# A change to a kernel

A Trainium2 kernel in raw Bass. Each change is traced through the code before it is run; then its result is given, and at the end why.

## The inputs

From the reference program:

~~~python
kernel_name = 'mk_metaformer_d1_conv_nhwc256_r4_10b186'
~~~

The reference program's inputs, by name, type and shape:

~~~text
x: float32 [32, 16, 16, 64]
L0_conv_w_q: float32 [1, 1, 64, 256]
L0_conv_w_k: float32 [1, 1, 64, 256]
L0_conv_w_v: float32 [1, 1, 64, 256]
L0_conv_w_local: float32 [3, 3, 256, 256]
L0_conv_b_local: float32 [256]
L0_conv_w_out: float32 [1, 1, 256, 64]
L0_conv_b_out: float32 [64]
L0_ffn_Wg: float32 [64, 8]
L0_ffn_bg: float32 [8]
L0_ffn_W1: float32 [8, 64, 256]
L0_ffn_b1: float32 [8, 256]
L0_ffn_W2: float32 [8, 256, 64]
L0_ffn_b2: float32 [8, 64]
~~~

## The kernel

This version passes the check below. Parts that the changes do not touch are left out, as marked.

~~~python
import numpy as np
import concourse.bass as bass
from concourse import mybir
from contextlib import ExitStack
F32 = mybir.dt.float32
F16 = mybir.dt.float16
U32 = mybir.dt.uint32
ACT = mybir.ActivationFunctionType
ALU = mybir.AluOpType
AX = mybir.AxisListType
B, HI, WI, C = 32, 16, 16, 64
HEADS, DK, WSZ = 8, 32, 8
HC = HEADS * DK
E, HID = 8, 256
P = 128
WT = WSZ * WSZ
NT = B * HI * WI // P
TG = 4
NG = NT // TG
GT = TG * P
IG = GT // (HI * WI)
PAIRS = HEADS // 2
EP = E // 2
TAPS = 9
PADW = WI + 2
CH = E * HID // P
EPS_C, EPS_T = 1e-6, 1e-5
SCALE = DK ** -0.5
XS = 16.0
WS = 16.0
def at(g, per, extra):
    i, off = g
    static = off * per + extra
    return static if i is None else i * (2 * per) + static
def sh(g, d):
    return (g[0], g[1] + d)
def real(g):
    return g[0] is not None or 0 <= g[1] < NG
def is_step(g, s):
    return g[0] is None and g[1] == s
def tile(g, u):
    return sh(g, u // TG), u % TG
def idx(g, per, extra=0):
    return at(g, per, extra)
def wait(eng, sem, value):
    if isinstance(value, int) and value <= 0:
        return
    eng.wait_ge(sem, value)
def steps(eng, body, first, last):
    for s in range(first, 4):
        body((None, s))
    with eng.Fori(2, NG // 2 - 1) as i:
        body((i, 0))
        body((i, 1))
    for s in range(NG - 2, last + 1):
        body((None, s))
def expert(c):
    return 2 * (c // 4) + c % 2, (c % 4) // 2
N2 = NT - 4 * TG
WARM = 18
TP = (TAPS + 1) // 2
QT = NT // 4
LOADS = (0, QT // 2, QT, 2 * QT, 3 * QT, NT)
GATE = 21
def program(nc, x, w_q, w_k, w_v, w_local, b_local, w_out, b_out, wg, bg, w1, b1, w2, b2, out):
    ctx = ExitStack()
    with ctx:
        def sb(name, shape, dt=F32):
            return ctx.enter_context(nc.sbuf_tensor(name, shape, dt))
        def sem(name):
            return ctx.enter_context(nc.semaphore(name))
        ident = sb("ident", [P, P])
        ident16 = sb("ident16", [P, P], F16)
        iota8 = sb("iota8", [P, E])
        sel = sb("sel", [2 * E, EP, P], F16)
        wq_sb = sb("wq_sb", [C, HC])
        wk_sb = sb("wk_sb", [C, HC])
        wv_sb = sb("wv_sb", [C, HC])
        wqT = sb("wqT", [DK, HEADS, 2, C])
        wkT = sb("wkT", [DK, HEADS, C])
        wvTh = sb("wvTh", [DK, HEADS, C])
        wvT = sb("wvT", [P, 2, C])
        wloc = sb("wloc", [P, 2, TAPS, HC])
        wo_sb = sb("wo_sb", [P, 2, C])
        wo_h = sb("wo_h", [DK, HEADS, C])
        vl = sb("vl", [P, TP, HC])
        vlT = sb("vlT", [P, TP, 2, P])
# ... lines 88 to 90 left out
        bg_sb = sb("bg_sb", [P, E])
        g32 = sb("g32", [P, HEADS * C])
        g_hi = sb("g_hi", [P, HEADS * C], F16)
        g_lo = sb("g_lo", [P, HEADS * C], F16)
        cv32 = sb("cv32", [C, TAPS * C])
# ... lines 96 to 111 left out
        xn = sb("xn", [P, 2, TG, 2, C])
        hl = sb("hl", [P, 2, TG, 2, C], F16)
        xsp = sb("xsp", [P, 2, IG, PADW, PADW], F16)
        bd = sb("bd", [P, 2, TG * 2, 2, WT])
        bt = sb("bt", [P, 2, TG * 2, P])
        aa = sb("aa", [P, 2, PAIRS, GT])
        sc = sb("sc", [P, 2, HEADS, WT])
        pe_ = sb("pe_", [P, 2, HEADS, WT])
        pn = sb("pn", [P, 2, HEADS * WT])
# ... lines 121 to 123 left out
        rs = sb("rs", [P, 2, HEADS])
# ... lines 125 to 145 left out
        banks = [ctx.enter_context(nc.psum_tensor(f"bank{i}", [P, 512], F32)) for i in range(8)]
# ... lines 147 to 153 left out
        idn = sem("idn")
# ... lines 155 to 185 left out
        bd_ready = sem("bd_ready")
        a_done = sem("a_done")
        a_ready = sem("a_ready")
        bt_done = sem("bt_done")
        bt_ready = sem("bt_ready")
        dots_done = sem("dots_done")
        mx_ready = sem("mx_ready")
# ... lines 193 to 195 left out
        rs_ready = sem("rs_ready")
        pn_ready = sem("pn_ready")
        pt_done = sem("pt_done")
        pt_ready = sem("pt_ready")
        z_done = sem("z_done")
        z_ready = sem("z_ready")
        conv_done = sem("conv_done")
        att_done = sem("att_done")
        y_ready = sem("y_ready")
        yt_done = sem("yt_done")
        x1_ready = sem("x1_ready")
        half_ready = sem("half_ready")
        st1_ready = sem("st1_ready")
        st_ready = sem("st_ready")
        xt2_done = sem("xt2_done")
        xs2_ready = sem("xs2_ready")
        gate_done = sem("gate_done")
        gate_step = sem("gate_step")
        tanh_ready = sem("tanh_ready")
        wt_done = sem("wt_done")
        wt_ready = sem("wt_ready")
        wb_done = sem("wb_done")
        wb_ready = sem("wb_ready")
        h_done = sem("h_done")
        gelu_ready = sem("gelu_ready")
        ffn2_done = sem("ffn2_done")
        yw_ready = sem("yw_ready")
        acc_ready = sem("acc_ready")
        f_done = sem("f_done")
        o_step = sem("o_step")
        out_ready = sem("out_ready")
        stored = [sem(f"stored{i}") for i in range(2)]
        block = ctx.enter_context(nc.Block())
        x_tiles = x.rearrange("(t p) d -> p t d", p=P)
        out_tiles = out.rearrange("(t p) d -> p t d", p=P)
        dots = [banks[0], banks[1]]
        ptb, zb = banks[2], banks[3]
        attb = banks[4]
        BTA, BTB, X16, XT32, A0, A1, YT, A2, A3 = range(9)
        turn = [banks[5 + k % 3] for k in range(9)]
        a_turn = (A0, A1, A2, A3)
        hidb = [banks[i] for i in range(4)]
        outb = [banks[4], banks[5]]
        ring = [banks[6], banks[7]]
        vlb = [banks[4], banks[3], banks[4]]
        vltb = [banks[3], banks[4], banks[3]]
        def w1_part(u):
            return slice(u * E * HID // 4, (u + 1) * E * HID // 4)
        def half(bank):
            return bank[:, 0:256].bitcast(F16)
        @block.sync
        def _(sp):
            def load_x(k):
                tiles = slice(LOADS[k], LOADS[k + 1])
                sp.dma_start(x_sb[:, tiles, :], x_tiles[:, tiles, :]).then_inc(xl[k], 16)
# ... lines 251 to 258 left out
            for k in range(2):
                sp.dma_start(rows[22:23, k * C:(k + 1) * C], b_out.unsqueeze(0)).then_inc(rows_in, 16)
            for k in range(2):
                sp.dma_start(wloc[:, k], w_local.rearrange("a b i o -> i (a b) o")[k * P:(k + 1) * P]).then_inc(wlocs, 16)
            for k in range(2, len(LOADS) - 1):
                load_x(k)
            sp.dma_start(bg_sb[:], bg.unsqueeze(0).broadcast_to([P, E])).then_inc(ffnw, 16)
            for h in range(2):
                sp.dma_start(wg_sb[h * C:(h + 1) * C, :], wg).then_inc(ffnw, 16)
# ... lines 268 to 273 left out
            def body(g):
                prv = sh(g, -1)
                if real(prv):
                    b = prv[1] % 2
                    wait(sp, out_ready, at(prv, 1, 1))
                    sp.dma_start(out_tiles[:, bass.ds(idx(prv, TG), TG), :], ob[:, b]).then_inc(stored[b], 16)
            steps(sp, body, 0, NG)
            for b in range(2):
                sp.wait_ge(stored[b], 16 * (NG // 2))
        @block.gpsimd
        def _(pool):
            nc.gpsimd.memset(ident[:], 0.0).then_inc(pself, 1)
            nc.gpsimd.iota(iota8[:], [[1, E]], base=0, channel_multiplier=0,
                           allow_small_or_imprecise_dtypes=True).then_inc(idn, 1)
            pool.wait_ge(pself, 1)
            nc.gpsimd.affine_select(out=ident[:], in_=ident[:], compare_op=ALU.not_equal, fill=1.0, base=0,
                                    pattern=[[-1, P]], channel_multiplier=1).then_inc(idn, 1)
            pool.wait_ge(idn, 2)
            nc.gpsimd.tensor_copy(ident16[:], ident[:]).then_inc(idn, 1)
            nc.gpsimd.memset(xsp[:], 0.0).then_inc(zeroed, 1)
            nc.gpsimd.memset(bd[:], 0.0).then_inc(zeroed, 1)
            def body(g):
                for u in range(TG):
                    t, v = tile(g, u)
                    if not real(t):
                        continue
                    wait(pool, rs_ready, at(t, TG, v + 1))
                    wait(pool, pt_done, at(t, TG, v - 1))
                    nc.gpsimd.tensor_tensor(pn[:, v % 2, :].rearrange("p (h j) -> p h j", h=HEADS), pe_[:, v % 2],
                                            rs[:, v % 2].unsqueeze(2).broadcast_to([P, HEADS, WT]),
                                            ALU.mult).then_inc(pn_ready, 1)
            steps(pool, body, 0, NG - 1)
            def experts(g):
                if not real(g):
                    return
                b = g[1] % 2
                wait(pool, f_done, at(g, 1, -1))
                wait(pool, yw_ready, at(g, EP, 2))
                nc.gpsimd.tensor_tensor(acc[:, b], yw[:, 0], yw[:, 1], ALU.add).then_inc(acc_ready, 1)
                for p in (2, 3):
                    wait(pool, yw_ready, at(g, EP, p + 1))
                    wait(pool, acc_ready, at(g, 3, p - 1))
                    nc.gpsimd.tensor_tensor(acc[:, b], acc[:, b], yw[:, p], ALU.add).then_inc(acc_ready, 1)
            steps(pool, experts, 0, NG - 1)
        @block.scalar
        def _(act):
            act.dma_start(wo_h[:], w_out[0, 0].rearrange("(h d) o -> d h o", d=DK)).then_inc(wout_in, 16)
            act.dma_start(wo_sb[:], w_out[0, 0].rearrange("(k i) o -> i k o", i=P)).then_inc(wout_in, 16)
            act.wait_ge(wT_done, 1)
            nc.scalar.copy(wqT[:], banks[0][0:DK, :].rearrange("p (h c) -> p h c", h=HEADS)
                           .unsqueeze(2).broadcast_to([DK, HEADS, 2, C])).then_inc(qk_ready, 1)
            act.wait_ge(wT_done, 2)
            nc.scalar.copy(wvTh[:], banks[2][0:DK, :].rearrange("p (h c) -> p h c", h=HEADS)).then_inc(v_ready, 1)
            nc.scalar.copy(wvT[:], banks[3][:, 0:2 * C].rearrange("p (k c) -> p k c", k=2)).then_inc(v_ready, 1)
            act.wait_ge(sq_in, 1)
            nc.scalar.sqrt(vb[:, 0:QT // 2], va[:, 0:QT // 2]).then_inc(sq_done, 1)
            def gate_tanh(t):
                wait(act, gate_step, at(t, GATE, 7))
                nc.scalar.activation(th[:, t[1] % 2], gap[:, t[1] % 2], ACT.Tanh, scale=0.5).then_inc(tanh_ready, 1)
            def weights_out(t):
                wait(act, wt_done, at(t, 1, 1))
                wait(act, wb_done, at(t, EP, -EP))
                nc.scalar.copy(wdT[:, t[1] % 2], half(ring[1])[0:2 * E]).then_inc(wt_ready, 1)
            def spread_out(t, p):
                wait(act, wb_done, at(t, EP, p + 1))
                wait(act, yw_ready, at(t, EP, -EP))
                nc.scalar.copy(wb[:, t[1] % 2, p], ring[p % 2][:]).then_inc(wb_ready, 1)
            first = (None, 0)
            def conv_weights_out(u):
# ... lines 343 to 356 left out
                if u == 3:
                    act.wait_ge(cw_done, 1)
                    nc.scalar.mul(cv32[:, 8 * C:], banks[3][0:C, 0:C], WS).then_inc(cw_ready, 1)
                    act.wait_ge(cw_done, 2)
                    nc.scalar.mul(cv32[:, 0:8 * C], banks[4][0:C, :], WS).then_inc(cw_ready, 1)
            def body(g):
                nxt = sh(g, 1)
                for u in range(TG):
                    if real(nxt):
                        if u == 1:
# ... lines 367 to 372 left out
                            nc.scalar.copy(xsp[:, b, :, 1:1 + HI, 1:1 + WI],
                                           src.rearrange("p (m y c) -> p m y c", m=IG, y=HI)).then_inc(xsp_ready, 1)
                        if u in (2, 3):
                            for pr in (2 * (u - 2), 2 * (u - 2) + 1):
                                wait(act, a_done, at(nxt, PAIRS, pr + 1))
                                wait(act, dots_done, at(nxt, TG, -TG))
                                src = turn[a_turn[pr]]
                                dst = aa[:, nxt[1] % 2, pr, :].rearrange("p (n ty c) -> p ty n c", n=2, c=WSZ)
                                nc.scalar.mul(dst, src[:].rearrange("p (ty n c) -> p ty n c", n=2, c=WSZ),
                                              1.0 / WS).then_inc(a_ready, 1)
                    t, v = tile(g, u)
                    if real(t):
                        wait(act, sub_ready, at(t, TG, v + 1))
                        wait(act, pn_ready, at(t, TG, v - 1))
                        wait(act, sum_ready, at(t, TG, v - 1))
                        nc.scalar.activation(pe_[:, v % 2], sc[:, v % 2], ACT.Exp,
# ... lines 389 to 392 left out
                    if real(t):
                        wait(act, pt_done, at(t, TG, v + 1))
                        wait(act, z_done, at(t, TG, v - 1))
                        nc.scalar.copy(pt[:, v % 2], ptb[:].rearrange("p (a b) -> p a b", a=PAIRS)).then_inc(pt_ready, 1)
                    t, v = tile(g, u - 3)
                    if real(t):
                        wait(act, z_done, at(t, TG, v + 1))
                        wait(act, att_done, at(t, 1, -1))
                        nc.scalar.copy(zs[:, t[1] % 2, v], zb[:].rearrange("p (a b) -> p a b", a=PAIRS)).then_inc(z_ready, 1)
                    if is_step(g, NG) and u == 0:
                        gate_tanh(first)
# ... lines 404 to 426 left out
            def experts(g):
                nxt = sh(g, 1)
                if is_step(g, 1):
                    act.wait_ge(sq_in, 5)
                    nc.scalar.sqrt(vb[:, N2:], va[:, N2:]).then_inc(sq_done, 1)
                for j in range(CH // 2):
                    if real(g):
                        for c in (2 * j, 2 * j + 1):
                            e, k = expert(c)
                            wait(act, h_done, at(g, CH, c + 1))
                            wait(act, ffn2_done, at(g, CH // 2, (c - 4) // 2 + 1))
                            nc.scalar.activation(hh[:, c % 4], hidb[c % 4][:], ACT.Gelu, scale=1.0 / (XS * WS),
                                                 bias=cols[:, 2 * e + k:2 * e + k + 1]).then_inc(gelu_ready, 1)
                    if j == 3 and real(nxt):
                        gate_tanh(nxt)
                    if j == 5 and real(nxt):
                        weights_out(nxt)
                    if j in (6, 7) and real(nxt):
                        spread_out(nxt, 2 * (j - 6))
                        spread_out(nxt, 2 * (j - 6) + 1)
            steps(act, experts, 0, NG - 1)
        @block.vector
        def _(dve):
            n = [0]
            def link(ins):
                n[0] += 1
                ins.then_inc(dself, 1)
                dve.wait_ge(dself, n[0])
            def variance(eps, lo, hi):
                me, qe, mo, qo = (st[:, lo:hi, k] for k in (1, 2, 4, 5))
                m, a, b_, v = (t[:, lo:hi] for t in (mean, va, vb, vc))
                link(nc.vector.tensor_tensor(m, me, mo, ALU.add))
                link(nc.vector.tensor_tensor(a, me, mo, ALU.subtract))
                link(nc.vector.tensor_tensor(b_, qe, qo, ALU.add))
                link(nc.vector.tensor_scalar(m, m, 0.5, None, ALU.mult))
                link(nc.vector.tensor_tensor(a, a, a, ALU.mult))
                link(nc.vector.tensor_scalar(b_, b_, 1.0 / C, eps, ALU.mult, ALU.add))
                link(nc.vector.scalar_tensor_tensor(v, a, 0.25, b_, ALU.mult, ALU.add))
                nc.vector.tensor_copy(a, v).then_inc(sq_in, 1)
            def rsqrt(count, lo, hi):
                r, a, b_, v = (t[:, lo:hi] for t in (rstd, va, vb, vc))
                dve.wait_ge(sq_done, count)
                link(nc.vector.reciprocal(r, b_))
                link(nc.vector.tensor_tensor(b_, r, r, ALU.mult))
                link(nc.vector.tensor_tensor(a, b_, v, ALU.mult))
                link(nc.vector.tensor_scalar(a, a, -0.5 * XS, 1.5 * XS, ALU.mult, ALU.add))
                link(nc.vector.tensor_tensor(r, r, a, ALU.mult))
            def statistics(lo, hi):
                dve.wait_ge(xl[max(k for k in range(len(xl)) if LOADS[k] <= lo)], 16)
                for v in range(lo, hi):
                    nc.vector.bn_stats(st[:, v, :], x_sb[:, v, :]).then_inc(st1_ready, 1)
            def split_g():
                dve.wait_ge(g_done, 1)
                link(nc.vector.tensor_scalar(g32[:], banks[4][:], WS, None, ALU.mult))
                link(nc.vector.tensor_copy(g_hi[:], g32[:]))
                nc.vector.tensor_tensor(g_lo[:], g32[:], g_hi[:], ALU.subtract).then_inc(g_ready, 1)
            dve.wait_ge(wT_done, 1)
            nc.vector.tensor_copy(wkT[:], banks[1][0:DK, :].rearrange("p (h c) -> p h c", h=HEADS)).then_inc(qk_ready, 1)
            statistics(0, QT // 2)
            dve.wait_ge(st1_ready, QT // 2)
            variance(EPS_C, 0, QT // 2)
            rsqrt(1, 0, QT // 2)
            def normalise(g, src, dup, hb):
                b = g[1] % 2
                for v in range(TG):
                    o = xn[:, b, v] if dup else xn[:, b, v, 0]
                    i = src[:, idx(g, TG, v), :]
                    if dup:
                        i = i.unsqueeze(1).broadcast_to([P, 2, C])
                    ins = nc.vector.tensor_scalar(o, i, mean[:, bass.ds(idx(g, TG, v), 1)],
                                                  rstd[:, bass.ds(idx(g, TG, v), 1)], ALU.subtract, ALU.mult)
                ins.then_inc(half_ready, 1)
                wait(dve, half_ready, at(g, 2, hb + 1))
                nc.vector.tensor_copy(hl[:, b, :, 0, :], xn[:, b, :, 0, :]).then_inc(half_ready, 1)
                wait(dve, half_ready, at(g, 2, hb + 2))
                nc.vector.tensor_tensor(hl[:, b, :, 1, :], xn[:, b, :, 0, :], hl[:, b, :, 0, :],
                                        ALU.subtract).then_inc(norm_ready, 1)
            def gate(t, residual_high=None):
                b = t[1] % 2
                done = [0]
                def step(ins):
                    done[0] += 1
                    ins.then_inc(gate_step, 1)
                def after():
                    wait(dve, gate_step, at(t, GATE, done[0]))
# ... lines 512 to 547 left out
            def second_xs(t):
                wait(dve, xt2_done, at(t, 1, 1))
                wait(dve, h_done, at(t, CH, -CH))
                nc.vector.tensor_copy(xs2[:, t[1] % 2], half(ring[0])).then_inc(xs2_ready, 1)
            first, second = (None, 0), (None, 1)
            def body(g):
                nxt, prv2, nn = sh(g, 1), sh(g, -2), sh(g, 2)
                if is_step(g, -1):
                    split_g()
                    dve.wait_ge(wvo_done, 1)
                    nc.vector.tensor_scalar(wvo[:], banks[0][:, 0:PAIRS * C].rearrange("p (a c) -> p a c", a=PAIRS),
                                            WS, None, ALU.mult).then_inc(wvo_ready, 1)
                if is_step(g, 3):
                    dve.wait_ge(ffnw, 16 * 6)
                    link(nc.vector.tensor_scalar(wg_sb[:], wg_sb[:], WS, None, ALU.mult))
                    link(nc.vector.tensor_copy(wg_hl[:, 0], wg_sb[:]))
                    nc.vector.tensor_tensor(wg_hl[:, 1], wg_sb[:], wg_hl[:, 0], ALU.subtract).then_inc(gatew_ready, 1)
                    dve.wait_ge(idn, 3)
                    nc.vector.tensor_tensor(
                        sel[:].rearrange("k p (e c) -> k (p e) c", e=2),
                        ident[0:2 * E, 0:E].unsqueeze(2).broadcast_to([2 * E, E, C]),
                        ident[0:2 * E, E:2 * E].unsqueeze(2).broadcast_to([2 * E, E, C]), ALU.add).then_inc(gatew_ready, 1)
                for u in range(TG):
                    t, v = tile(g, u)
                    if real(t):
                        src = dots[v % 2][:].rearrange("p (h j) -> p h j", h=HEADS)
                        wait(dve, dots_done, at(t, TG, v + 1))
                        nc.vector.tensor_reduce(mx[:, v % 2], src, axis=AX.X, op=ALU.max).then_inc(mx_ready, 1)
                        wait(dve, mx_ready, at(t, TG, v + 1))
                        wait(dve, exp_ready, at(t, TG, v - 1))
# ... lines 578 to 580 left out
                    if real(t):
                        wait(dve, exp_ready, at(t, TG, v + 1))
                        nc.vector.reduce_sum(sm[:, v % 2], pe_[:, v % 2], axis=AX.X).then_inc(sum_ready, 1)
                        wait(dve, sum_ready, at(t, TG, v + 1))
                        wait(dve, pn_ready, at(t, TG, v - 1))
                        nc.vector.reciprocal(rs[:, v % 2], sm[:, v % 2]).then_inc(rs_ready, 1)
                    if u == 1 and real(nxt):
                        b = nxt[1] % 2
# ... lines 589 to 594 left out
                        for k in range(2):
                            nc.vector.tensor_copy(dst[k * C:(k + 1) * C, :, :, :, k, :], src[k * C:(k + 1) * C]).then_inc(bd_ready, 1)
                    if u == 2 and real(prv2):
                        src = turn[YT][:].rearrange("p (t k c) -> p t k c", t=TG, k=2)
                        b = prv2[1] % 2
                        wait(dve, yt_done, at(prv2, 1, 1))
                        xs = x_sb[:, bass.ds(idx(prv2, TG), TG), :]
                        xd = x1[:, bass.ds(idx(prv2, TG), TG), :]
                        nc.vector.tensor_tensor(tmp[:, b], src[:, :, 0], xs, ALU.add).then_inc(x1_ready, 1)
                        wait(dve, x1_ready, at(prv2, 2, 1))
                        nc.vector.tensor_tensor(xd, src[:, :, 1], tmp[:, b], ALU.add).then_inc(x1_ready, 1)
                        wait(dve, x1_ready, at(prv2, 2, 2))
                        for v in range(TG):
                            ins = nc.vector.bn_stats(st[:, idx(prv2, TG, v), :], x1[:, idx(prv2, TG, v), :])
                        ins.then_inc(st_ready, 1)
                    if u == 0 and real(g):
                        for k in range(2):
                            wait(dve, bt_done, at(g, 2, k + 1))
                            wait(dve, z_done, at(g, TG, -TG))
                            nc.vector.tensor_copy(bt[:, g[1] % 2, k * TG:(k + 1) * TG],
                                                  turn[BTA + k][:].rearrange("p (a b) -> p a b", a=TG)).then_inc(bt_ready, 1)
                    if is_step(g, -1) and u == 3:
                        dve.wait_ge(cols_done, 1)
                        nc.vector.tensor_copy(cols[:], banks[1][:, 0:23]).then_inc(cols_ready, 1)
                    if is_step(g, 0) and u == 0:
                        link(nc.vector.memset(ybias[:], 0.0))
                        dve.wait_ge(ybias_done, 1)
                        dve.wait_ge(cols_ready, 1)
                        nc.vector.tensor_tensor(ybias[0:C, :], banks[1][0:C, 256:257], cols[0:C, 22:23], ALU.add).then_inc(ybias_ready, 1)
                    if is_step(g, 0) and u == 3:
                        dve.wait_ge(cw_ready, 2)
                        cvt = cv32[:].rearrange("p (t c) -> p t c", t=TAPS)
                        nc.vector.tensor_copy(cv[0:C, :, 0, :], cvt).then_inc(cv_ready, 1)
                        dve.wait_ge(cv_ready, 1)
                        nc.vector.tensor_tensor(cv[0:C, :, 1, :], cvt, cv[0:C, :, 0, :], ALU.subtract).then_inc(cv_ready, 1)
                    if is_step(g, 3):
                        dve.wait_ge(w1_high, u + 1)
                        nc.vector.scalar_tensor_tensor(w1_lo[:, w1_part(u)], w1_sb[:, w1_part(u)], WS, w1_hi[:, w1_part(u)],
                                                       ALU.mult, ALU.subtract).then_inc(w1_ready, 1)
                    if is_step(g, -1) and u == 1:
                        statistics(QT // 2, QT)
# ... lines 636 to 650 left out
                        rsqrt(4, 0, N2)
                    if is_step(g, NG - 1):
                        if u == 1:
                            normalise(first, x1, False, 2 * NG)
                        if u == 3:
                            second_xs(first)
                            normalise(second, x1, False, 2 * NG)
                    if is_step(g, NG) and u == 0:
                        gate(first)
                    if u == 3:
                        if real(nn):
                            wait(dve, xt32_done, at(nn, 1, -1))
                            normalise(nn, x_sb, True, 0)
                    if is_step(g, -1) and u == 3:
                        rsqrt(2, QT // 2, QT)
            steps(dve, body, -2, NG + 1)
            def experts(g):
                nxt, nn, prv = sh(g, 1), sh(g, 2), sh(g, -1)
                if is_step(g, 1):
                    dve.wait_ge(st_ready, NG)
                    variance(EPS_T, N2, NT)
                def pair_out(t, p):
                    wait(dve, ffn2_done, at(t, CH // 2, 2 * p + 2))
                    wait(dve, wb_ready, at(t, EP, p + 1))
                    wait(dve, acc_ready, at(t, 3, (-2, -2, -1, 0)[p]))
                    nc.vector.scalar_tensor_tensor(yw[:, p], outb[p % 2][:], cols[:, 16 + p:17 + p], wb[:, t[1] % 2, p],
                                                   ALU.add, ALU.mult).then_inc(yw_ready, 1)
                halves = ring[0][:].rearrange("p (t k c) -> p t k c", t=TG, k=2)
                def residual_high():
                    wait(dve, f_done, at(prv, 1, 1))
                    nc.vector.tensor_tensor(tmp[:, prv[1] % 2], halves[:, :, 0], x1[:, bass.ds(idx(prv, TG), TG), :],
                                            ALU.add).then_inc(o_step, 1)
                for j in range(CH // 2):
                    if j == 0:
                        if real(prv):
                            pair_out(prv, 3)
                        if real(nxt):
                            second_xs(nxt)
                    if j in (2, 4, 6) and real(g):
                        pair_out(g, j // 2 - 1)
                    if is_step(g, 1) and j == 4:
                        rsqrt(5, N2, NT)
                    if j == 3:
                        if real(nxt):
                            gate(nxt, residual_high if real(prv) else None)
                        elif real(prv):
                            residual_high()
                        if real(prv):
                            b = prv[1] % 2
                            wait(dve, stored[b], at(sh(prv, -b), 8, 0))
                            wait(dve, o_step, at(prv, 1, 1))
                            nc.vector.tensor_tensor(ob[:, b], halves[:, :, 1], tmp[:, b], ALU.add).then_inc(out_ready, 1)
                    if j == 7 and real(nn):
                        wait(dve, xt2_done, at(nn, 1, -1))
                        normalise(nn, x1, False, 2 * NG)
            steps(dve, experts, 0, NG)
        @block.tensor
        def _(pe):
            pe.wait_ge(idn, 2)
            for _ in range(WARM):
                nc.tensor.transpose(banks[7][:, 0:P], ident[:], ident[:])
            pe.wait_ge(wqk_in, 32)
            for bank, w in ((banks[0], wq_sb), (banks[1], wk_sb), (banks[2], wv_sb)):
                if w is wv_sb:
                    pe.wait_ge(wv_in, 16)
                for h in range(HEADS):
                    last = nc.tensor.transpose(bank[0:DK, h * C:(h + 1) * C], w[:, h * DK:(h + 1) * DK], ident[0:C, 0:C])
                if w is wk_sb:
                    last.then_inc(wT_done, 1)
            for k in range(2):
                last = nc.tensor.transpose(banks[3][:, k * C:(k + 1) * C], wv_sb[:, k * P:(k + 1) * P], ident[0:C, 0:C])
            last.then_inc(wT_done, 1)
            pe.wait_ge(qk_ready, 2)
            for h in range(HEADS):
                last = nc.tensor.matmul(banks[4][:, h * C:(h + 1) * C], wqT[:, h].rearrange("p a c -> p (a c)"), wkT[:, h],
                                        start=True, stop=True)
            last.then_inc(g_done, 1)
            pe.wait_ge(v_ready, 2)
            pe.wait_ge(idn, 3)
            pe.wait_ge(wout_in, 32)
            for h in range(HEADS):
                o = (h % 2) * C
                last = nc.tensor.matmul(banks[0][o:o + C, (h // 2) * C:(h // 2 + 1) * C], wvTh[:, h], wo_h[:, h],
                                        start=True, stop=True)
            last.then_inc(wvo_done, 1)
            def conv_weights(u):
                if u == 0:
                    pe.wait_ge(wlocs, 32)
                    for j in range(2):
                        for hf in range(2):
                            for ic in range(2):
                                last = nc.tensor.matmul(vlb[j][hf * C:(hf + 1) * C, :], wvT[:, ic],
                                                        wloc[:, ic, 4 * j + hf:4 * j + hf + 3:2, :], start=(ic == 0), stop=(ic == 1))
                        last.then_inc(vl_done, 1)
                if u == 1:
                    pe.wait_ge(vl_ready, 1)
                    for ic in range(2):
                        last = nc.tensor.matmul(vlb[2][0:C, 0:HC], wvT[:, ic], wloc[:, ic, TAPS - 1], start=(ic == 0), stop=(ic == 1))
                    last.then_inc(vl_done, 1)
                for j in range(3):
# ... lines 751 to 770 left out
            def do_a(nxt, pr):
                b = nxt[1] % 2
                bank = turn[a_turn[pr]]
                rhs = xsp[:, b, :, 1:1 + HI, 1:1 + WI]
                for hv, wsp in enumerate((g_hi, g_lo)):
                    last = nc.tensor.matmul(bank[:], wsp[:, pr * P:(pr + 1) * P], rhs, start=(hv == 0), stop=(hv == 1))
                last.then_inc(a_done, 1)
            def second_xt(t):
                wait(pe, norm_ready, at(t, 1, NG + 1))
                wait(pe, wb_ready, at(t, EP, -1))
                for k in range(TG):
                    last = nc.tensor.transpose(half(ring[0])[:, k * P:(k + 1) * P],
                                               hl[:, t[1] % 2, k].rearrange("p a c -> p (a c)"), ident16[:])
                last.then_inc(xt2_done, 1)
            def gate_logits(t):
                wait(pe, xs2_ready, at(t, 1, 1))
                wait(pe, wb_ready, at(t, EP, 0))
                for v in range(TG):
                    last = nc.tensor.matmul(ring[1][:, v * 2 * E:(v + 1) * 2 * E], xs2[:, t[1] % 2, v * P:(v + 1) * P],
                                            wg_hl[:].rearrange("p k e -> p (k e)"), start=True, stop=True)
                last.then_inc(gate_done, 1)
            def weights_t(t):
                wait(pe, gate_step, at(t, GATE, GATE))
                for k in range(TG):
                    last = nc.tensor.transpose(half(ring[1])[0:2 * E, k * P:(k + 1) * P],
                                               wdh[:, t[1] % 2, k].rearrange("p a e -> p (a e)"), ident16[:])
                last.then_inc(wt_done, 1)
            def spread(t, p):
                wait(pe, wt_ready, at(t, 1, 1))
                if p == 0:
                    wait(pe, out_ready, at(sh(t, -2), 1, 1))
                wait(pe, wb_ready, at(t, EP, p - 1))
                nc.tensor.matmul(ring[p % 2][:], sel[:, p], wdT[:, t[1] % 2], start=True, stop=True).then_inc(wb_done, 1)
            first = (None, 0)
            def body(g):
                nxt, prv, prv2 = sh(g, 1), sh(g, -1), sh(g, -2)
                for u in range(TG):
                    t, v = tile(g, u)
                    if real(t):
                        b = t[1] % 2
                        if v == 0:
                            wait(pe, a_ready, at(t, PAIRS, PAIRS))
                            wait(pe, bd_ready, at(t, 2, 2))
                        wait(pe, sub_ready, at(t, TG, v - 1))
                        if is_step(t, 0) and v == 1:
                            pe.wait_ge(ybias_ready, 1)
                        for pr in range(PAIRS):
                            for w in range(2):
                                last = nc.tensor.matmul(
                                    dots[v % 2][w * WT:(w + 1) * WT, pr * P:(pr + 1) * P],
                                    aa[:, b, pr, w * TG * WT + v * WT:w * TG * WT + (v + 1) * WT],
                                    bd[:, b, 2 * v + w].rearrange("p a j -> p (a j)"), start=True, stop=True)
                        last.then_inc(dots_done, 1)
                    nb = nxt[1] % 2
                    if u == 0 and real(g):
                        for k in range(2):
                            if k == 0 and real(sh(g, -3)):
                                wait(pe, x1_ready, at(sh(g, -3), 2, 2))
                            if k == 1:
                                wait(pe, a_ready, at(g, PAIRS, 3))
                            for a in range(TG):
                                last = nc.tensor.transpose(turn[BTA + k][:, a * P:(a + 1) * P],
                                                           bd[:, g[1] % 2, k * TG + a].rearrange("p a j -> p (a j)"), ident[:])
                            last.then_inc(bt_done, 1)
                    if u == 1:
                        if real(prv):
                            wait(pe, y_ready, at(prv, 1, 0))
                            if is_step(prv, 0):
                                pe.wait_ge(cv_in, 16)
                            for k in range(TAPS):
                                rhs = xsp[:, prv[1] % 2, :, k // 3:k // 3 + HI, k % 3:k % 3 + WI]
                                last = nc.tensor.matmul(attb[:], cv[:, k].rearrange("p a c -> p (a c)"), rhs,
                                                        start=(k == 0), stop=False, skip_group_check=True)
                            last.then_inc(conv_done, 1)
                        if real(nxt):
                            wait(pe, norm_ready, at(nxt, 1, 1))
                            wait(pe, a_ready, at(nxt, PAIRS, 0))
                            for k in range(TG):
                                last = nc.tensor.transpose(half(turn[X16])[:, k * P:(k + 1) * P],
                                                           hl[:, nb, k].rearrange("p a c -> p (a c)"), ident16[:])
                            last.then_inc(x16_done, 1)
                            wait(pe, bt_ready, at(nxt, 2, -1))
                            for k in range(TG):
                                last = nc.tensor.transpose(turn[XT32][:, k * P:(k + 1) * P],
                                                           xn[:, nb, k].rearrange("p a c -> p (a c)"), ident[:])
                            last.then_inc(xt32_done, 1)
                    if u == 2:
                        if real(nxt):
                            if is_step(nxt, 0):
                                pe.wait_ge(g_ready, 1)
                            wait(pe, xsp_ready, at(nxt, 1, 1))
                            wait(pe, bt_ready, at(nxt, 2, 0))
                            do_a(nxt, 0)
                            do_a(nxt, 1)
                        if real(prv2):
                            if real(nxt):
                                wait(pe, bd_ready, at(nxt, 2, 2))
                            else:
                                wait(pe, bt_ready, 2 * NG)
                                wait(pe, x1_ready, at(prv2, 2, 0))
                            wait(pe, y_ready, at(prv2, 1, 1))
                            for k in range(TG):
                                last = nc.tensor.transpose(turn[YT][:, k * P:(k + 1) * P], ys[:, prv2[1] % 2, k * P:(k + 1) * P], ident[:])
                            last.then_inc(yt_done, 1)
                    if is_step(g, NG - 1) and u == 3:
                        pe.wait_ge(bt_ready, 2 * NG)
                        second_xt(first)
                    if is_step(g, NG) and u == 0:
                        pe.wait_ge(gatew_ready, 2)
                        gate_logits(first)
                    if is_step(g, NG) and u == 2:
                        weights_t(first)
                    if u == 3:
                        if real(nxt):
                            wait(pe, a_ready, at(nxt, PAIRS, 1))
                            do_a(nxt, 2)
                            wait(pe, a_ready, at(nxt, PAIRS, 2))
                            do_a(nxt, 3)
                        if real(prv):
                            wait(pe, z_ready, at(prv, TG, TG))
                            for k in range(2):
                                for hf in range(2):
                                    pr = 2 * hf + k
                                    last = nc.tensor.matmul(attb[hf * C:(hf + 1) * C, :], wvo[:, pr], zs[:, prv[1] % 2, :, pr, :],
                                                            start=False, stop=(k == 1), skip_group_check=True)
                            last.then_inc(att_done, 1)
                    if is_step(g, -1) and u == 3:
                        pe.wait_ge(rows_in, 16 * 5)
                        nc.tensor.transpose(banks[1][:, 0:23], rows[:], ident[0:23, 0:23]).then_inc(cols_done, 1)
                    if is_step(g, 0):
                        if u == 0:
                            pe.wait_ge(cols_ready, 1)
                            for k in range(2):
                                last = nc.tensor.matmul(banks[1][0:C, 256:257], wo_sb[:, k], cols[:, 20 + k:21 + k],
                                                        start=(k == 0), stop=(k == 1))
                            last.then_inc(ybias_done, 1)
                        conv_weights(u)
                    t, v = tile(g, u - 2)
                    if real(t):
                        wait(pe, pn_ready, at(t, TG, v + 1))
                        wait(pe, pt_ready, at(t, TG, v))
                        for pr in range(PAIRS):
                            last = nc.tensor.transpose(ptb[:, pr * P:(pr + 1) * P], pn[:, v % 2, pr * P:(pr + 1) * P], ident[:])
                        last.then_inc(pt_done, 1)
                    t, v = tile(g, u - 3)
                    if real(t):
                        wait(pe, pt_ready, at(t, TG, v + 1))
                        wait(pe, bt_ready, at(t, 2, 2))
                        wait(pe, z_ready, at(t, TG, v))
                        zo = zb[:].rearrange("p (a y n c) -> p a y n c", a=PAIRS, y=WSZ, n=2)
                        for w in range(2):
                            last = nc.tensor.matmul(zo[:, :, :, w, :], bt[:, t[1] % 2, 2 * v + w],
                                                    pt[:, v % 2, :, w * WT:(w + 1) * WT], start=True, stop=True)
                        last.then_inc(z_done, 1)
                    if is_step(g, NG) and u in (2, 3):
                        spread(first, 2 * (u - 2))
                        spread(first, 2 * (u - 2) + 1)
            steps(pe, body, -1, NG + 1)
            pe.wait_ge(w1_ready, 4)
            def experts(g):
                nxt, prv = sh(g, 1), sh(g, -1)
                def ffn2(t, j):
                    for c in (2 * j, 2 * j + 1):
                        e, k = expert(c)
                        hf = (e % 2) * C
                        wait(pe, gelu_ready, at(t, CH, c + 1))
                        if k == 0 and c % 2 == 0:
                            wait(pe, yw_ready, at(t, EP, c // 4 - 1))
                        last = nc.tensor.matmul(outb[(c // 4) % 2][hf:hf + C, :], w2_sb[:, e, k], hh[:, c % 4],
                                                start=(k == 0), stop=(k == 1))
                    last.then_inc(ffn2_done, 1)
                for j in range(CH // 2):
                    if real(g):
                        for c in (2 * j, 2 * j + 1):
                            e, k = expert(c)
                            if c == 0:
                                wait(pe, xs2_ready, at(g, 1, 1))
                            wait(pe, gelu_ready, at(g, CH, c - 3))
                            o = (2 * e + k) * P
                            nc.tensor.matmul(hidb[c % 4][:], w1_hi[:, o:o + P], xs2[:, g[1] % 2], start=True, stop=False)
                            nc.tensor.matmul(hidb[c % 4][:], w1_lo[:, o:o + P], xs2[:, g[1] % 2], start=False,
                                             stop=True).then_inc(h_done, 1)
                    if j == 0 and real(prv):
                        ffn2(prv, CH // 2 - 1)
                    if j > 0 and real(g):
                        ffn2(g, j - 1)
                    if j == 0 and real(nxt):
                        second_xt(nxt)
                    if j == 1 and real(nxt):
                        gate_logits(nxt)
                    if j == 3 and real(prv):
                        wait(pe, acc_ready, at(prv, 3, 3))
                        if not real(nxt):
                            wait(pe, out_ready, at(prv, 1, 0))
                            wait(pe, wb_ready, EP * NG)
                        for k in range(TG):
                            last = nc.tensor.transpose(ring[0][:, k * P:(k + 1) * P], acc[:, prv[1] % 2, k * P:(k + 1) * P], ident[:])
                        last.then_inc(f_done, 1)
                    if j == 5 and real(nxt):
                        weights_t(nxt)
                    if j in (6, 7) and real(nxt):
                        spread(nxt, 2 * (j - 6))
                        spread(nxt, 2 * (j - 6) + 1)
            steps(pe, experts, 0, NG)
_INS = ['x', 'L0_conv_w_q', 'L0_conv_w_k', 'L0_conv_w_v', 'L0_conv_w_local', 'L0_conv_b_local', 'L0_conv_w_out',
        'L0_conv_b_out', 'L0_ffn_Wg', 'L0_ffn_bg', 'L0_ffn_W1', 'L0_ffn_b1', 'L0_ffn_W2', 'L0_ffn_b2']
def kernel(**inputs):
# ... lines 978 to 981 left out
    for name in _INS:
# ... lines 983 to 986 left out
        args.append(nc.dram_tensor(f"in_{name}", a.shape, mybir.dt.from_np(a.dtype), kind="ExternalInput").ap())
    args.append(nc.dram_tensor("out", (B * HI * WI, C), F32, kind="ExternalOutput").ap())
# ... lines 989 to 992 left out
~~~

## The check

Each version is built for the chip and then run in the instruction-level simulator with its race detector on. The run must end, and the outputs must be finite and agree with the reference within bounds. A version can fail by a data race, a semaphore race, a deadlock, NaN or inf, wrong values, a read of memory that it has not written, or a refusal by the build. The simulator fills memory that was never written with NaN and refuses most reads of bytes that still belong to an earlier tile.

## Change 1, to the kernel above

~~~diff
--- before.py
+++ after.py
@@ -71,6 +71,8 @@
             return ctx.enter_context(nc.semaphore(name))
         ident = sb("ident", [P, P])
         ident16 = sb("ident16", [P, P], F16)
+        swap16 = sb("swap16", [P, P], F16)
+        par = sb("par", [P, 2])
         iota8 = sb("iota8", [P, E])
         sel = sb("sel", [2 * E, EP, P], F16)
         wq_sb = sb("wq_sb", [C, HC])
@@ -206,6 +208,7 @@
         x1_ready = sem("x1_ready")
         half_ready = sem("half_ready")
         st1_ready = sem("st1_ready")
+        par_ready = sem("par_ready")
         st_ready = sem("st_ready")
         xt2_done = sem("xt2_done")
         xs2_ready = sem("xs2_ready")
@@ -231,8 +234,8 @@
         dots = [banks[0], banks[1]]
         ptb, zb = banks[2], banks[3]
         attb = banks[4]
-        BTA, BTB, X16, XT32, A0, A1, YT, A2, A3 = range(9)
-        turn = [banks[5 + k % 3] for k in range(9)]
+        XS_, X16, XT32, A0, A1, YT, A2, A3 = range(8)
+        turn = [banks[5 + k % 3] for k in range(8)]
         a_turn = (A0, A1, A2, A3)
         hidb = [banks[i] for i in range(4)]
         outb = [banks[4], banks[5]]
@@ -290,6 +293,10 @@
                                     pattern=[[-1, P]], channel_multiplier=1).then_inc(idn, 1)
             pool.wait_ge(idn, 2)
             nc.gpsimd.tensor_copy(ident16[:], ident[:]).then_inc(idn, 1)
+            for w in range(2):
+                pool.wait_ge(idn, 3 + w)
+                nc.gpsimd.tensor_copy(swap16[:].rearrange("p (a n c) -> p a n c", n=2, c=WSZ)[:, :, w],
+                                      ident16[:].rearrange("p (a n c) -> p a n c", n=2, c=WSZ)[:, :, 1 - w]).then_inc(idn, 1)
             nc.gpsimd.memset(xsp[:], 0.0).then_inc(zeroed, 1)
             nc.gpsimd.memset(bd[:], 0.0).then_inc(zeroed, 1)
             def body(g):
@@ -299,9 +306,12 @@
                         continue
                     wait(pool, rs_ready, at(t, TG, v + 1))
                     wait(pool, pt_done, at(t, TG, v - 1))
-                    nc.gpsimd.tensor_tensor(pn[:, v % 2, :].rearrange("p (h j) -> p h j", h=HEADS), pe_[:, v % 2],
-                                            rs[:, v % 2].unsqueeze(2).broadcast_to([P, HEADS, WT]),
-                                            ALU.mult).then_inc(pn_ready, 1)
+                    for k in range(2):
+                        ins = nc.gpsimd.tensor_tensor(
+                            pn[:, v % 2, :].rearrange("p (a y k c) -> p a k y c", a=PAIRS, k=2, c=WSZ)[:, :, k],
+                            pe_[:, v % 2].rearrange("p (a k) (y c) -> p a k y c", k=2, c=WSZ)[:, :, k],
+                            rs[:, v % 2, k::2].unsqueeze(2).unsqueeze(3).broadcast_to([P, PAIRS, WSZ, WSZ]), ALU.mult)
+                    ins.then_inc(pn_ready, 1)
             steps(pool, body, 0, NG - 1)
             def experts(g):
                 if not real(g):
@@ -480,6 +490,9 @@
                 link(nc.vector.tensor_scalar(g32[:], banks[4][:], WS, None, ALU.mult))
                 link(nc.vector.tensor_copy(g_hi[:], g32[:]))
                 nc.vector.tensor_tensor(g_lo[:], g32[:], g_hi[:], ALU.subtract).then_inc(g_ready, 1)
+            dve.wait_ge(idn, 2)
+            nc.vector.tensor_reduce(par[:], ident[:].rearrange("p (a n c) -> p n a c", n=2, c=WSZ), axis=AX.XY,
+                                    op=ALU.add).then_inc(par_ready, 1)
             dve.wait_ge(wT_done, 1)
             nc.vector.tensor_copy(wkT[:], banks[1][0:DK, :].rearrange("p (h c) -> p h c", h=HEADS)).then_inc(qk_ready, 1)
             statistics(0, QT // 2)
@@ -608,11 +621,20 @@
                             ins = nc.vector.bn_stats(st[:, idx(prv2, TG, v), :], x1[:, idx(prv2, TG, v), :])
                         ins.then_inc(st_ready, 1)
                     if u == 0 and real(g):
-                        for k in range(2):
-                            wait(dve, bt_done, at(g, 2, k + 1))
-                            wait(dve, z_done, at(g, TG, -TG))
-                            nc.vector.tensor_copy(bt[:, g[1] % 2, k * TG:(k + 1) * TG],
-                                                  turn[BTA + k][:].rearrange("p (a b) -> p a b", a=TG)).then_inc(bt_ready, 1)
+                        wait(dve, z_done, at(g, TG, -TG))
+                        if is_step(g, 0):
+                            dve.wait_ge(par_ready, 1)
+                        for swapped in range(2):
+                            if swapped:
+                                wait(dve, bt_done, at(g, 1, 1))
+                                src = turn[XS_][:, 0:TG * C].rearrange("p (t c) -> p t c", t=TG)
+                            else:
+                                src = xn[:, g[1] % 2, :, 0, :]
+                            for w in range(2):
+                                k = w ^ swapped
+                                dst = bt[:, g[1] % 2].rearrange("p (t n) j -> p t n j", n=2)
+                                nc.vector.tensor_scalar(dst[:, :, w, k * C:(k + 1) * C], src, par[:, k:k + 1], None,
+                                                        ALU.mult).then_inc(bt_ready, 1)
                     if is_step(g, -1) and u == 3:
                         dve.wait_ge(cols_done, 1)
                         nc.vector.tensor_copy(cols[:], banks[1][:, 0:23]).then_inc(cols_ready, 1)
@@ -660,6 +682,7 @@
                     if u == 3:
                         if real(nn):
                             wait(dve, xt32_done, at(nn, 1, -1))
+                            wait(dve, bt_done, at(nn, 1, -1))
                             normalise(nn, x_sb, True, 0)
                     if is_step(g, -1) and u == 3:
                         rsqrt(2, QT // 2, QT)
@@ -726,7 +749,7 @@
                                         start=True, stop=True)
             last.then_inc(g_done, 1)
             pe.wait_ge(v_ready, 2)
-            pe.wait_ge(idn, 3)
+            pe.wait_ge(idn, 5)
             pe.wait_ge(wout_in, 32)
             for h in range(HEADS):
                 o = (h % 2) * C
@@ -823,15 +846,11 @@
                         last.then_inc(dots_done, 1)
                     nb = nxt[1] % 2
                     if u == 0 and real(g):
-                        for k in range(2):
-                            if k == 0 and real(sh(g, -3)):
-                                wait(pe, x1_ready, at(sh(g, -3), 2, 2))
-                            if k == 1:
-                                wait(pe, a_ready, at(g, PAIRS, 3))
-                            for a in range(TG):
-                                last = nc.tensor.transpose(turn[BTA + k][:, a * P:(a + 1) * P],
-                                                           bd[:, g[1] % 2, k * TG + a].rearrange("p a j -> p (a j)"), ident[:])
-                            last.then_inc(bt_done, 1)
+                        wait(pe, a_ready, at(g, PAIRS, 3))
+                        for hv in range(2):
+                            last = nc.tensor.matmul(turn[XS_][:, 0:TG * C], swap16[:], hl[:, g[1] % 2, :, hv, :],
+                                                    start=(hv == 0), stop=(hv == 1))
+                        last.then_inc(bt_done, 1)
                     if u == 1:
                         if real(prv):
                             wait(pe, y_ready, at(prv, 1, 0))
@@ -849,7 +868,8 @@
                                 last = nc.tensor.transpose(half(turn[X16])[:, k * P:(k + 1) * P],
                                                            hl[:, nb, k].rearrange("p a c -> p (a c)"), ident16[:])
                             last.then_inc(x16_done, 1)
-                            wait(pe, bt_ready, at(nxt, 2, -1))
+                            if real(sh(g, -3)):
+                                wait(pe, x1_ready, at(sh(g, -3), 2, 2))
                             for k in range(TG):
                                 last = nc.tensor.transpose(turn[XT32][:, k * P:(k + 1) * P],
                                                            xn[:, nb, k].rearrange("p a c -> p (a c)"), ident[:])
@@ -859,21 +879,21 @@
                             if is_step(nxt, 0):
                                 pe.wait_ge(g_ready, 1)
                             wait(pe, xsp_ready, at(nxt, 1, 1))
-                            wait(pe, bt_ready, at(nxt, 2, 0))
+                            wait(pe, bt_ready, at(nxt, 4, 0))
                             do_a(nxt, 0)
                             do_a(nxt, 1)
                         if real(prv2):
                             if real(nxt):
                                 wait(pe, bd_ready, at(nxt, 2, 2))
                             else:
-                                wait(pe, bt_ready, 2 * NG)
+                                wait(pe, bd_ready, 2 * NG)
                                 wait(pe, x1_ready, at(prv2, 2, 0))
                             wait(pe, y_ready, at(prv2, 1, 1))
                             for k in range(TG):
                                 last = nc.tensor.transpose(turn[YT][:, k * P:(k + 1) * P], ys[:, prv2[1] % 2, k * P:(k + 1) * P], ident[:])
                             last.then_inc(yt_done, 1)
                     if is_step(g, NG - 1) and u == 3:
-                        pe.wait_ge(bt_ready, 2 * NG)
+                        pe.wait_ge(a_ready, PAIRS * NG)
                         second_xt(first)
                     if is_step(g, NG) and u == 0:
                         pe.wait_ge(gatew_ready, 2)
@@ -915,7 +935,7 @@
                     t, v = tile(g, u - 3)
                     if real(t):
                         wait(pe, pt_ready, at(t, TG, v + 1))
-                        wait(pe, bt_ready, at(t, 2, 2))
+                        wait(pe, bt_ready, at(t, 4, 4))
                         wait(pe, z_ready, at(t, TG, v))
                         zo = zb[:].rearrange("p (a y n c) -> p a y n c", a=PAIRS, y=WSZ, n=2)
                         for w in range(2):
~~~

### Trace

1. The diff, in order.
   - SBUF: `swap16` (256 B per partition) and `par` (8 B).
   - Semaphore: `par_ready`.
   - Banks: `turn` shrinks from 9 to 8 names, with BTA and BTB replaced by `XS_`.
   - Pool: two copies build `swap16`, so `idn` ends at 5.
   - Pool: the `pn` product is split into two instructions, with one increment.
   - Vector: `par` is reduced from `ident`.
   - Vector: `bt` is built by four `tensor_scalar`, so `bt_ready` is 4 per group.
   - Vector: `normalise(nn, ...)` also waits on `bt_done`.
   - PE: `idn` wait is 5, and the eight BT transposes become two matmuls with `swap16`.
   - PE: waits before XT32, A0, YT, the first `second_xt` and z are changed.

2. Bank table. Before, `5 + k % 3` gave BTA 5, BTB 6, X16 7, XT32 5, A0 6, A1 7, YT 5, A2 6, A3 7. After, XS_ 5, X16 6, XT32 7, A0 5, A1 6, YT 7, A2 5, A3 6. The ring stays `banks[6], banks[7]`, so YT moves from a bank outside the ring to `ring[1]`.

3. `swap16`. The copies wait for `idn` 3 and then 4, and reach 5. Copy w=0 writes blocks n=0 from `ident16` n=1, and w=1 the reverse, so every column is written. PE waits for 5 before its first read. Operands are SBUF and F16, legal on GpSimd. Closed.

4. `par`. `idn` 2 requires both iota and affine_select, because the third increment itself waits for 2. The reduce over a and c leaves par[p, n] = 1 where p lies in an 8-block of parity n. `par_ready` 1 is waited at group 0 before the first use. Closed.

5. `pn` split. For k=0 and 1, heads 2a+k land at (a, y, k, c); together they fill all 512 columns. `rs[:, v % 2, k::2]` has 4 heads, broadcast to [P, 4, 8, 8]. Is one increment on the second instruction enough? Each Q7 core serves its own 16 partitions in turn, and the Trainium skill ("GPSIMD Engine Reference") says completion needs all eight cores done. A core starts the second after its share of the first, so the first is covered. Closed.

6. `bt` contents. With swapped=0, (w,k) = (0,0), (1,1); with swapped=1, (0,1), (1,0). All four blocks are written. The swap matmul brings the row of the other parity, in 256 columns of bank 5. Row order (y, k, c) matches the new `pn` order. The z wait `at(t, 4, 4)` is 4 for group 0 and 4·NG for the last. Closed.

7. Overwrites of `xn` and `hl`. The XS matmul of g reads `hl[:, g % 2]`, and `normalise(nn)` rewrites that slot. Its `bt_done` wait `at(nn, 1, -1)` is g+1, meaning XS of g finished. For nn=0 it is -1 and skipped. The Vector reads of `xn` precede in its queue, and Vector's own waits for its later `mx_ready` stand between them and the rewrite; the XT32 read by PE has its own wait. Closed.

8. Steady rotation at a middle step, g=5.
   - XS_(5) after A2(5): `a_ready` 4·5+3=23. Good.
   - X16(6) after A3(6): `a_ready` 24. Good.
   - XT32(7) after YT(7) of group 2: `x1_ready` 6. Good.
   - A0(5) after XS_: `bt_ready` 24, all of groups 0 to 5. Good.
   - A1(6) after X16: `xsp_ready` 7. Good.
   - YT(7) after XT32 of group 6: `bd_ready` 14. Good.
   - A2(5) after A0: `a_ready` 4·6+1=25. A3 after A1: 26. Good.

   At g=-1 the waits are zero or absent and the banks are free of evacuations. Closed.

9. Drain steps, YT at g=NG-1. `bd_ready` 2·NG frees XT32, and `x1_ready` 2(NG-3) frees the earlier YT. `second_xt(first)` writes bank 6 after `a_ready` 4·NG, so A3 is out. Closed.

10. `gate_logits(first)` at step NG, u=0 writes bank 7, last used by YT of group NG-3. It waits for `xs2_ready` 1, which Vector raises at step NG-1, u=3, after waiting at u=2 for its own `x1_ready` of NG-3. Closed.

11. Step NG, u=2 on PE. `real(prv2)` holds for NG-2, so the transposes write all 512 columns of `turn[YT]`, bank 7, then `yt_done`. Do they wait for the gate's read of the logits there? The waits are `bd_ready`, `x1_ready` and `y_ready`. The `y_ready` producer and the gate body are left out, so this overlap is undecided.

12. The instruction next on the same queue decides more. Directly after YT comes
    `if is_step(g, NG) and u == 2: weights_t(first)`, whose only wait is `gate_step` at GATE, 21. It transposes into `half(ring[1])[0:2 * E, ...]`: bank 7, partitions 0 to 15, all 512 F16 elements of four tiles, 1 KiB. The reader of YT is Vector at step NG, u=2: `wait(dve, yt_done, at(prv2, 1, 1))`, then two adds reading `turn[YT]`. `gate(first)` stands at step NG, u=0 in Vector's queue, before those adds. Thus `gate_step` 21 is reached without them, and cannot cover them. No `x1_ready` wait for group NG-2 stands between the YT transposes and `weights_t`. In the passing code YT was bank 5 and `weights_t` bank 7, so none was needed.

13. Could another edge close it? `yt_done` only orders PE before Vector. Vector's adds have no predecessor role for anything PE waits on before `weights_t`. The Trainium skill's PSUM page says TensorE writing and VectorE reading one bank and quadrant together raises `PSUM_COLLISION`, with wrong data read; a wait must guard the bank. None does. This holds on every schedule.

14. More of the same kind. `spread(first, 1)` and `spread(first, 3)` write bank 7 whole at u=2 and u=3 of step NG, gated by `wt_ready` and `wb_ready`, never by `x1_ready` of NG-2. At step NG+1, u=2, YT of group NG-1 writes bank 7 with `x1_ready` 2(NG-1), which does not cover the Scalar read of spread 3's result.

15. Deadlock check: the changed waits name increments produced earlier in the rotation, and totals fit (4·NG, 2·NG, NG). Small SBUF growth, no illegal operand found.

16. Weighing. The steady rotation is well guarded. The drain is not: moving YT into `ring[1]` leaves the Vector reads of YT for group NG-2 unordered with `weights_t(first)` in bank 7. Wrong values would follow too, but the race detector should report the unordered PSUM accesses first. The forecast is a data race.

Verdict before the run: it fails with a data race (chance of passing: 5 in 100).

### Result

The version failed with a data race.

~~~text
PsumBankConflict: PSUM bank conflict (core 0): PE WRITE(bank7) and the earlier DVE READ(bank7) both use PSUM bank 7, partitions 0-31, and nothing orders them: the earlier instruction is DVE instruction #682 and engine PE is only synchronized with DVE instructions through #680.
Prior Instruction I-2609 : DVE TensorScalarPtr wait:S[gate_step]>=1 out=[dt.float32@lg_set:[[64, 128], [1, 32]]] in=[dt.float32@bank7_set+8:[[512, 128], [16, 4], [1, 8]], 0.00390625, dt.float32@lg_set:[[64, 128], [1, 32]]] op0=AluOpType.mult reverse0=False op1=AluOpType.add reverse1=False apply_transpose=False is_tensor_scalar_addr=False is_scalar_tensor_tensor=True is_tensor_tensor_scan=False negate_second_output=False  update:S[gate_step]++1
Current Instruction I-4581 :  PE Matmult wait:S[y_ready]>=15 out=[dt.float32@bank7_set:[[512, 128], [1, 128]]] in=[dt.float32@ident_set:[[128, 128], [1, 128]], dt.float32@ys_set:[[1024, 128], [1, 128]]] start_tensor_calc=True stop_tensor_calc=True is_transpose=True tile_size=(128, 128) tile_position=(0, 0) 
~~~

## Trying a fix

The PE write waits for `y_ready` 15, hence `prv2` is group 14 (NG is 16) and the write is YT at step NG, u=2. The DVE read, instruction #682, waits for `gate_step` 1 and reads the logits in bank 7; it likely stands in the left-out body of `gate(first)`. PE is synchronized with DVE only through #680. Step 11 left this pair undecided; step 12 chose `weights_t`. The eight-name `turn` put YT, index 5, into `ring[1]`. A repair must keep YT out of both ring banks. Turning the rotation by one gives YT and XT32 bank 5, XS_, A0 and A2 bank 6, X16, A1 and A3 bank 7, and cures `weights_t` and `spread` too. Bank 6 then last holds XS_, so the wait before `second_xt(first)` becomes `bt_ready` 4·NG, not `a_ready`.

~~~diff
--- before.py
+++ after.py
@@ -236,5 +236,5 @@
         attb = banks[4]
         XS_, X16, XT32, A0, A1, YT, A2, A3 = range(8)
-        turn = [banks[5 + k % 3] for k in range(8)]
+        turn = [banks[5 + (k + 1) % 3] for k in range(8)]
         a_turn = (A0, A1, A2, A3)
         hidb = [banks[i] for i in range(4)]
@@ -894,5 +894,5 @@
                             last.then_inc(yt_done, 1)
                     if is_step(g, NG - 1) and u == 3:
-                        pe.wait_ge(a_ready, PAIRS * NG)
+                        pe.wait_ge(bt_ready, 4 * NG)
                         second_xt(first)
                     if is_step(g, NG) and u == 0:
~~~

The rotation is only relabelled, so its steady waits still fit. YT in bank 5 no longer meets the gate, `weights_t` or `spread`. Bank 7 last holds A3, whose read the dots wait of group NG-1 covers before `gate_logits(first)`. Vector raises `bt_ready` to 64 at u=0 of step NG-1, before it waits for `xt2_done`, so no deadlock appears. The remaining risk is a second fault in the new `bt` or `pn` patterns, or in left-out lines; passing is likely. Chance of passing: 88 in 100.

The patched version passed the check.

The run confirms both hunks together; neither was tested alone, and the patched version was not run on a chip. The patch cures the fault and gives up no part of the change. "A repair must keep YT out of both ring banks" is too strong: YT could stay in bank 7 with drain waits for the gate's reads before YT, YT's reads before `weights_t(first)`, and spread 3's copy before the last YT. That the reported read stands in `gate(first)` is inferred from its `gate_step` wait and increment, since most of the body of `gate` is left out.

## Why change 1 failed

The rule comes from the message: a write needs an order after another engine's read of the same bank and partitions. Before the change, `YT` had bank 5 and the ring had banks 6 and 7, so separate banks protected the logits and no wait was needed. A chip would be exposed too: the PSUM page reports error 1004 and wrong read data, and YT could replace logits not yet read.

The trace in hindsight. The forecast was right. Steps 2 and 12 decided it: `YT` had entered `ring[1]`, with no wait added for the drain.

The reported pair is the one step 11 left open ("this overlap is undecided"). The result settles it: the waits before YT do not cover the gate's read. The pair in steps 12 and 13, YT's Vector reads against `weights_t(first)`, is a second consequence of the same placement. The printed waits support it, but it was not the pair reported. The patched version lacks it, since YT is in bank 5 and `weights_t` in bank 7.

Step 14's claim about the Scalar read after spread 3 rests on left-out lines. The patched version keeps YT off that bank as well.

In step 8, "the waits are zero or absent" at g=-1 holds only for the waits on earlier groups: A1 still waits for `xsp_ready` 1, and A2 and A3 for `a_ready` 1 and 2.

To carry over. When a bank rotation is shortened, recompute every name's bank and compare it with the other users of those banks, the drain steps included. For each shared bank, find what orders the old readers before the new write, and what orders the new readers before the next write.
